# A change to a kernel

A Trainium2 kernel in raw Bass. Each change is traced through the code before it is run; then its result is given, and at the end why.

## The inputs

From the reference program:

~~~python
kernel_name = 'mk_decoder_preln_d2_seqx_r8_6b60b1'
~~~

The reference program's inputs, by name, type and shape:

~~~text
x: float32 [8, 256, 128]
ctx_1024: float32 [8, 256, 128]
L0_attn_Wq: float32 [128, 128]
L0_attn_Wk: float32 [128, 8]
L0_attn_Wv: float32 [128, 8]
L0_attn_Wo: float32 [128, 128]
L0_xattn_Wq: float32 [128, 128]
L0_xattn_bq: float32 [128]
L0_xattn_Wk: float32 [128, 128]
L0_xattn_bk: float32 [128]
L0_xattn_Wv: float32 [128, 128]
L0_xattn_bv: float32 [128]
L0_xattn_Wo: float32 [128, 128]
L0_xattn_bo: float32 [128]
L0_ffn_router_w: float32 [8, 128]
L0_ffn_w1: float32 [8, 512, 128]
L0_ffn_b1: float32 [8, 512]
L0_ffn_w2: float32 [8, 128, 512]
L0_ffn_b2: float32 [8, 128]
L1_attn_in_proj_w: float32 [384, 128]
L1_attn_in_proj_b: float32 [384]
L1_attn_out_proj_w: float32 [128, 256]
L1_attn_out_proj_b: float32 [128]
L1_attn_dyn_w: float32 [240, 128]
L1_attn_dyn_b: float32 [240]
L1_xattn_w_q: float32 [128, 128]
L1_xattn_w_kv: float32 [128, 256]
L1_xattn_w_proj: float32 [128, 128]
L1_xattn_w_rel: float32 [1, 16]
L1_ffn_scale: float32 [128]
L1_ffn_centroids: float32 [8, 128]
L1_ffn_up_w: float32 [8, 128, 512]
L1_ffn_down_w: float32 [8, 256, 128]
~~~

## The kernel

This version passes the check below. Parts that the changes do not touch are left out, as marked.

~~~python
from contextlib import ExitStack, contextmanager
import concourse.bass as bass
from concourse import mybir
F32 = mybir.dt.float32
BF16 = mybir.dt.bfloat16
F32R = mybir.dt.float32r
I32 = mybir.dt.int32
ALU = mybir.AluOpType
ACT = mybir.ActivationFunctionType
AX = mybir.AxisListType
P = 128
B, S, D = 8, 256, 128
H, HD = 16, 8
TILES = B * S // P
HALVES = S // P
LN_EPS = 1e-5
RMS_EPS = 1e-6
SCALE = HD ** -0.5
RSQRT_SEED = 1597463007.0
QUAD = 4
NQUAD = H // QUAD
SLOTS = 6
ROWS_QK = SLOTS * HD
ROW_REL = ROWS_QK
ROWS_MAX = 96
ROW_M = 96
ROWS_ALL = 98
VW = HD + 1
VCOLS = H * VW + 32
STACKS = 3
VBUFS = 4
SBANKS = 3
@contextmanager
def phase_semaphores(nc, name):
    taken = []
    def sem(nm):
        taken.append(nc.alloc_semaphore(f"{name}_{nm}"))
        return taken[-1]
    yield sem
    with nc.Block() as block:
        @block.gpsimd
        def _(pool):
            nc.clear_and_free_semaphores(taken)
def newton_rsqrt(eng, done, base, var, gain, eps, y, t):
    k = 0
    def step(ins):
        nonlocal k
        ins.then_inc(done, 1)
        k += 1
        eng.wait_ge(done, base + k)
    step(eng.tensor_scalar(t[0], var, gain, eps, ALU.mult, ALU.add))
    step(eng.tensor_scalar(y.bitcast(I32), t[0].bitcast(I32), -0.5, RSQRT_SEED, ALU.mult, ALU.add))
    for last in (False, True):
        step(eng.tensor_tensor(t[1], y, y, ALU.mult))
# ... lines 55 to 63 left out
NEWTON_STEPS = 12
SCORES_LAG = 6
TICK = (
# ... lines 67 to 69 left out
    (4, "xnt", 2, 0), (5, "read_xnt", 2, 0),
    (6, "qk", 2, 0), (7, "load", 1, 0), (7, "read_qk", 2, 0),
    (7, "pv", -2, 3), (8, "ot", -2, 1),
    (9, "v", 2, 0), (10, "read_v", 2, 0),
# ... lines 74 to 81 left out
    def add(kind, v, k=0):
        if 0 <= v < n:
            out.append((kind, v, k))
# ... lines 85 to 101 left out
def attention_phase(nc, name, x_all, ident, layers, ctxT, scratch, stackQ, stackK, Vp, first_load=None):
    n = B * len(layers)
    with ExitStack() as ctx:
        def sb(nm, shape, dt):
            return ctx.enter_context(nc.sbuf_tensor(f"{name}_{nm}", shape, dt))
        def ps(nm, shape):
            return ctx.enter_context(nc.psum_tensor(f"{name}_{nm}", shape, F32))
# ... lines 109 to 113 left out
        xn = sb("xn", [P, HALVES, D], F32)
# ... lines 115 to 130 left out
        W = []
# ... lines 132 to 155 left out
        s_w = sem("s_w")
# ... lines 157 to 168 left out
        s_xnT = sem("s_xnT")
        s_qk_mm = sem("s_qk_mm")
        s_qk = sem("s_qk")
        s_part = sem("s_part")
        s_parts = sem("s_parts")
        s_spill = sem("s_spill")
# ... lines 175 to 194 left out
        STEPS = attention_steps(n)
        n_w = sum(4 + (4 if i in biased else 0) for i in range(len(layers))) - 4
        def layer(v):
            return layers[v // B]
        def head_of(v, h):
            return 0 if layer(v)["mqa"] else h
        def loaded(v, half):
            shared = sum(layer(u)["mqa"] for u in range(v + 1))
            return 32 * (v + 1) - (16 * shared if half else 0)
        def stats(v):
            return min(v + 1, 2) + max(v - B + 1, 0)
        def stat_tiles(v):
            return {0: (0, HALVES), 1: (HALVES, TILES - HALVES)}.get(v, (HALVES * (v % B), HALVES))
        def misc_of(k):
            return miscB if k == 0 else miscA
        def kvT(v):
            if layer(v)["ctx"]:
                return ctxT[:, (v % B) * S:(v % B + 1) * S]
            return xnT[v % 2][:, :]
        block = ctx.enter_context(nc.Block())
        @block.sync
        def _(sp):
# ... lines 217 to 222 left out
            for lay, w in zip(layers, W):
                for k in ("wq", "wk", "wv", "wo"):
                    sp.dma_start(w[k][:, :], lay[k]).then_inc(s_w0 if w is W[0] else s_w, 16)
                if "bq" in w:
                    for k in ("bq", "bk", "bv"):
                        sp.dma_start(w[k][:, :], lay[k]).then_inc(s_w, 16)
                    sp.dma_start(w["bo"][:, 0, :], lay["bo"].partition_broadcast(P)).then_inc(s_w, 16)
            if first_load:
                sp.dma_start(ctxT[:, :], first_load["ctxT"]).then_inc(s_ctx, 16)
            if rel is not None:
                sp.wait_ge(s_rel, 9)
                for qk, at, src in ((0, 0, relrow[:, 0:3, :]), (1, 3, relrow[:, 0:3, :]),
                                    (0, 3, relrow[:, 4:5, :].to_broadcast([H, 3, S])),
                                    (1, 0, relrow[:, 3:4, :].to_broadcast([H, 3, S]))):
                    sp.dma_start(rel_scratch[qk, at:at + 3].rearrange("c h q -> h c q"), src).then_inc(s_rel_w, 16)
                sp.wait_ge(s_rel_w, 16 * 5)
                for i in range(STACKS):
                    for qk, dst in ((0, stackQ[i]), (1, stackK[i])):
                        sp.dma_start(dst[ROW_REL:ROW_REL + 6, :, :], rel_scratch[qk]).then_inc(s_relrows, 16)
            def load(v):
                if v >= STACKS:
                    sp.wait_ge(s_scores, H * (v - STACKS + 1))
                elif first_load:
                    sp.wait_ge(s_zeros, 2 * (v + 1))
                sp.wait_ge(s_spill, 96 * (v + 1))
                for half in range(2):
                    lo = half * H // 2
                    sp.dma_start(stackQ[v % STACKS][0:ROWS_QK, lo:lo + H // 2, :],
                                 scratch[v % 2, 0].rearrange("s (d h) q -> (s d) h q", h=H)[:, lo:lo + H // 2, :])\
                        .then_inc(s_load[half], 16)
                    if layer(v)["mqa"]:
                        nk = 1 - half
                    else:
                        nk = H // 2
                    if nk:
                        sp.dma_start(stackK[v % STACKS][0:ROWS_QK, lo:lo + nk, :],
                                     scratch[v % 2, 1].rearrange("s (d h) q -> (s d) h q", h=H)[:, lo:lo + nk, :])\
                            .then_inc(s_load[half], 16)
            for kind, v, k in STEPS:
                if kind == "read_qk":
                    sp.wait_ge(s_parts, v + 1)
                    if v >= 2:
                        sp.wait_ge(s_load[0], loaded(v - 2, 0))
                        sp.wait_ge(s_load[1], loaded(v - 2, 1))
                    parts = parts_[v % 2]
                    for qk, groups in ((0, ((0, 1, 3), (1, 1, 2), (2, 1, 1))), (1, ((0, 3, 1), (0, 2, 1), (0, 1, 1)))):
                        slot = 0
                        for part, many, times in groups:
                            src = parts[:, part:part + many, qk, :]
                            if times > 1:
                                src = parts[:, part:part + 1, qk, :].to_broadcast([P, times, S])
                            m = many * times
                            sp.dma_start(scratch[v % 2, qk, slot:slot + m].rearrange("s p q -> p s q"), src)\
                                .then_inc(s_spill, 16)
                            slot += m
                elif kind == "load":
                    load(v)
                elif kind == "read_negm":
                    sp.wait_ge(s_mlo, v + 1)
                    for c in range(2):
                        sp.dma_start(stackQ[v % STACKS][ROW_M + c:ROW_M + c + 1, :, :], mparts[:, c, :])\
                            .then_inc(s_mrows, 16)
        def cut(eng, v):
            qk32, parts = qk32_[v % 2], parts_[v % 2]
            eng.wait_ge(s_qk, v + 1)
            if v >= 1:
                eng.wait_ge(s_parts, v)
            if v >= 2:
                eng.wait_ge(s_spill, 96 * (v - 1))
            eng.tensor_tensor(parts[:, 1, :, :], qk32[:, :, :], parts[:, 0, :, :], ALU.subtract).then_inc(s_part, 1)
            eng.tensor_tensor(r32[:, :, :], qk32[:, :, :], parts[:, 0, :, :], ALU.subtract).then_inc(s_part, 1)
            eng.wait_ge(s_part, 2 * v + 2)
            eng.tensor_tensor(parts[:, 2, :, :], r32[:, :, :], parts[:, 1, :, :], ALU.subtract).then_inc(s_parts, 1)
        @block.gpsimd
        def _(pool):
            if first_load:
                pool.memset(ident[:, :], 0.0).then_inc(s_ident, 1)
                pool.wait_ge(s_ident, 1)
                pool.affine_select(out=ident[:, :], in_=ident[:, :], compare_op=ALU.not_equal, fill=1.0,
                                   base=0, pattern=[[-1, P]], channel_multiplier=1).then_inc(s_ident, 1)
                for t in Vp:
                    pool.memset(t[:, :, :], 1.0).then_inc(s_vones, 1)
            if rel is not None:
                pool.iota(pos[:, :], [[1, S]], base=0, channel_multiplier=0,
                          allow_small_or_imprecise_dtypes=True).then_inc(s_rel, 1)
            b1 = B * biased[0] if biased else 0
            for kind, v, k in STEPS:
                if kind == "stat" and v > 0:
                    lo, m = stat_tiles(v)
                    pool.wait_ge(s_stat, stats(v))
                    if v >= B:
                        pool.wait_ge(s_norm, v - B + 1)
                    newton_rsqrt(pool, s_newton, NEWTON_STEPS * (stats(v) - 1), mv[:, lo:lo + m, 1], 1.0, LN_EPS,
                                 rstd[:, lo:lo + m], [t[:, 0:m] for t in nt])
                elif kind == "read_qk":
                    cut(pool, v)
                    if v // B in biased:
                        xt = x_all[:, 2 * (v % B):2 * (v % B) + 2, :]
                        bo = W[v // B]["bo"][:, :, :].to_broadcast([P, HALVES, D])
                        if v == b1:
                            pool.wait_ge(s_bo, 1)
                        pool.wait_ge(s_norm, v + 1)
                        pool.tensor_tensor(xt, xt, bo, ALU.add).then_inc(s_xbias, 1)
                    if first_load and 1 <= v <= STACKS:
                        pool.wait_ge(s_parts, v + 1)
                        pool.memset(stackK[v - 1][ROW_M:ROWS_ALL, :, :], 1.0).then_inc(s_kones, 1)
                        pool.wait_ge(s_kones, v)
        @block.scalar
        def _(act):
            for kind, v, k in STEPS:
                if kind == "read_xnt":
                    act.wait_ge(s_xnT_mm, v + 1)
                    act.activation(xnT[v % 2][:, :], miscA[:, 0:S], ACT.Copy).then_inc(s_xnT, 1)
                    if v == 0:
                        for i in biased:
                            act.wait_ge(s_w, 16 * n_w)
                            if first_load:
                                act.wait_ge(s_ident, 2)
                            act.activation(W[i]["bvw"][:, :], ident[:, :], ACT.Identity, bias=W[i]["bv"][:, 0:1], scale=0.0)\
                                .then_inc(s_bvw, 1)
                elif kind == "read_qk":
                    act.wait_ge(s_qk_mm, v + 1)
                    qk32, parts = qk32_[v % 2], parts_[v % 2]
                    if v >= 2:
                        act.wait_ge(s_parts, v - 1)
                        act.wait_ge(s_spill, 96 * (v - 1))
                    w = W[v // B]
                    if "bq" in w:
                        if v == B * biased[0]:
                            act.wait_ge(s_w, 16 * n_w)
                        for c, bias in ((0, w["bq"]), (1, w["bk"])):
                            act.activation(qk32[:, c, :], miscB[:, c * S:(c + 1) * S], ACT.Identity, bias=bias[:, 0:1])
                            ins = act.activation(parts[:, 0, c, :], miscB[:, c * S:(c + 1) * S], ACT.Identity, bias=bias[:, 0:1])
                    else:
                        act.activation(qk32[:, :, :].rearrange("p a b -> p (a b)"), miscB[:, :], ACT.Copy)
                        ins = act.activation(parts[:, 0, :, :].rearrange("p a b -> p (a b)"), miscB[:, :], ACT.Copy)
                    ins.then_inc(s_qk, 1)
                elif kind == "read_v":
                    act.wait_ge(s_v_mm, v + 1)
                    if v == 0 and first_load:
                        act.wait_ge(s_vones, VBUFS)
                    if v >= VBUFS:
                        act.wait_ge(s_pv, NQUAD * (v - VBUFS + 1))
                    nh = 1 if layer(v)["mqa"] else H
                    act.activation(
                        Vp[v % VBUFS][:, :, 0:nh * VW].rearrange("p k (h w) -> p k h w", w=VW)[:, :, :, 0:HD],
                        miscB[:, 0:2 * P].rearrange("p (k c) -> p k c", k=2)[:, :, 0:nh * HD].rearrange("p k (h w) -> p k h w", w=HD),
                        ACT.Copy).then_inc(s_v, 1)
                elif kind == "scores":
                    m = H * v + k
                    act.wait_ge(s_scores, m + 1)
                    q = m // QUAD
                    if k % QUAD == 0 and q >= 2:
                        act.wait_ge(s_pv, q - 1)
                    act.activation(prob[q % 2][:, m % QUAD, :, :].rearrange("p b c -> p (b c)"),
                                   scoresP[m % SBANKS][:, :, :].rearrange("p b c -> p (b c)"),
                                   ACT.Exp, scale=SCALE).then_inc(s_exp, 1)
                elif kind == "ot":
                    act.wait_ge(s_pv, NQUAD * v + 2 * k + 2)
                    if v >= 1:
                        act.wait_ge(s_fin_mm, 2 * (v - 1) + k + 1)
                    act.activation(oT[k][:, :, :].rearrange("p a b -> p (a b)"),
                                   outP[:, :, :].rearrange("p a b -> p (a b)"), ACT.Copy).then_inc(s_oT, 1)
                elif kind == "read_ont":
                    act.wait_ge(s_ont_mm, v + 1)
                    if v >= 1:
                        act.wait_ge(s_out_mm, v)
                    act.activation(onT[:, :], miscA[:, 0:S], ACT.Copy).then_inc(s_onT, 1)
        @block.vector
        def _(dve):
            def clear(i):
                if first_load:
                    for t in (stackQ[i], stackK[i]):
                        dve.memset(t[0:ROW_M, :, :].rearrange("p h q -> p (h q)").bitcast(F32), 0.0).then_inc(s_zeros, 1)
# ... lines 397 to 400 left out
                def step(ins):
                    nonlocal k
                    ins.then_inc(s_rel, 1)
                    k += 1
                    dve.wait_ge(s_rel, k)
# ... lines 406 to 484 left out
        def _(pe):
            if first_load:
                pe.wait_ge(s_ident, 2)
            for kind, v, k in STEPS:
                if kind == "xnt":
# ... lines 490 to 492 left out
                    elif v >= 1:
                        pe.wait_ge(s_xnT, v)
                    if v == 1 and biased:
                        w = W[biased[0]]
# ... lines 497 to 502 left out
                elif kind == "qk":
                    pe.wait_ge(s_xnT, v + 1)
                    if v >= 4:
                        pe.wait_ge(s_on, 2 * (v - 4) + 1)
# ... lines 507 to 510 left out
                    if v == B:
                        pe.wait_ge(s_w, 16 * n_w)
                    if first_load and layer(v)["ctx"]:
                        pe.wait_ge(s_ctx, 16)
# ... lines 515 to 517 left out
                elif kind == "v":
                    pe.wait_ge(s_qk, v + 1)
                    nv = HD if layer(v)["mqa"] else D
                    for c in range(HALVES):
# ... lines 522 to 538 left out
                elif kind == "negm":
# ... lines 540 to 542 left out
                    else:
                        pe.wait_ge(s_xnT, min(v + 3, n))
                    for c in range(HALVES):
                        ins = pe.transpose(miscA[0:H, c * P:(c + 1) * P], mx[v % 2][:, c, :], ident[:, :])
# ... lines 547 to 574 left out
                elif kind == "fin":
# ... lines 576 to 581 left out
                    else:
                        pe.wait_ge(s_xnT, min(v + 5, n))
                        pe.wait_ge(s_mlo, min(v + 2, n))
                    for c in range(HALVES):
# ... lines 586 to 602 left out
def attention_buffers(nc):
    with ExitStack() as ctx:
        def sb(nm, shape, dt):
            return ctx.enter_context(nc.sbuf_tensor(nm, shape, dt))
        yield ([sb(f"stackQ{i}", [ROWS_ALL, H, S], BF16) for i in range(STACKS)],
               [sb(f"stackK{i}", [ROWS_ALL, H, S], BF16) for i in range(STACKS)],
               [sb(f"Vp{i}", [P, HALVES, VCOLS], F32) for i in range(VBUFS)])
CHUNKS = 4
CT = TILES // CHUNKS
CN = CT * P
E = 8
# ... lines 614 to 626 left out
        self.s_xnT = sem("s_xnT")
def norm_stats(dve, n, x_all):
    for c in range(CHUNKS):
        for i in range(CT * c, CT * c + CT):
            dve.bn_stats(n.bn[:, i, :], x_all[:, i, :]).then_inc(n.s_bn, 1)
        dve.wait_ge(n.s_bn, CT * (c + 1))
        for i in range(CT * c, CT * c + CT):
            ins = dve.bn_aggr(n.mv[:, i, :], n.bn[:, i, :])
        ins.then_inc(n.s_stat, 1)
FIRST = slice(0, CT)
REST = slice(CT, TILES)
def roots(pool, n, k, var, eps, out):
    newton_rsqrt(pool, n.s_newton, NEWTON_STEPS * k, var, 1.0, eps, out, [t[:, 0:var.shape[1]] for t in n.nt])
def norm_roots(pool, n, k, tiles):
    pool.wait_ge(n.s_stat, tiles.stop // CT)
    roots(pool, n, k, n.mv[:, tiles, 1], LN_EPS, n.rstd[:, tiles])
def norm_turn(pe, n, c, src, ident):
    pe.wait_ge(n.s_norm, c + 1)
    if c >= 2:
        pe.wait_ge(n.s_xnT, c - 1)
    for i in range(CT):
        ins = pe.transpose(n.turnP[c % 2][:, i * P:(i + 1) * P], src(i), ident[:, :])
    ins.then_inc(n.s_turn, 1)
def norm_copy(act, n, c):
    act.wait_ge(n.s_turn, c + 1)
    act.activation(n.xnT[:, c * CN:(c + 1) * CN], n.turnP[c % 2][:, :], ACT.Copy).then_inc(n.s_xnT, 1)
def ffn_phase(nc, name, x_all, ident, gated, experts, router, rms_scale, gate_scratch, out=None):
    n_up = 4
    n_down = 2 if gated else 4
    w_cols = experts.shape[2]
    M_COLS = (n_up + n_down) * P
    with ExitStack() as ctx:
        def sb(nm, shape, dt=F32):
            return ctx.enter_context(nc.sbuf_tensor(f"{name}_{nm}", shape, dt))
        def ps(nm, shape):
            return ctx.enter_context(nc.psum_tensor(f"{name}_{nm}", shape, F32))
# ... lines 663 to 665 left out
        xn = acc[:, :].rearrange("p (t d) -> p t d", d=D)
# ... lines 667 to 673 left out
        first = sb("first", [P, TILES, E])
# ... lines 675 to 677 left out
        at = sb("at", [P, TILES, 1])
# ... lines 679 to 716 left out
        s_spill = sem("s_spill")
# ... lines 718 to 738 left out
        U = 2 * CHUNKS
        PAIRS = E // 2
        def past(i, u, k=0, per_unit=1):
            return i * (U * per_unit) + (u + 2) * per_unit + k + 1
        def rms_roots(pool, g, k, tiles):
            pool.tensor_tensor(ms[:, tiles], n.mv[:, tiles, 1], n.rstd[:, tiles], ALU.mult).then_inc(s_ms, 1)
            pool.wait_ge(s_ms, 2 * g + 1)
            pool.tensor_tensor(ms[:, tiles], ms[:, tiles], n.rstd[:, tiles], ALU.mult).then_inc(s_ms, 1)
            pool.wait_ge(s_ms, 2 * g + 2)
            roots(pool, n, k, ms[:, tiles], RMS_EPS, rms[:, tiles])
        block = ctx.enter_context(nc.Block())
        @block.sync
        def _(sp):
            sp.dma_start(rT[:, :], router).then_inc(s_in, 16)
            if gated:
                sp.dma_start(scale_b[:, :], rms_scale.partition_broadcast(P)).then_inc(s_in, 16)
            for e in range(2):
                sp.dma_start(wts[e][:, :], experts[e]).then_inc(s_wts[e], 16)
            sp.wait_ge(s_gT, 1)
            sp.dma_start(gate_scratch, gT[:, :]).then_inc(s_spill, 16)
            sp.wait_ge(s_spill, 16)
            by_expert = gate_scratch.rearrange("(t e) p -> e t p", e=E)
            for e in range(2):
                sp.dma_start(gb[e][:, :, :], by_expert[e].partition_broadcast(P)).then_inc(s_gb[e], 16)
            with sp.Fori(0, PAIRS - 1) as i:
                for e in range(2):
                    sp.wait_ge(s_split[e], i + 1)
                    sp.dma_start(wts[e][:, :], experts[bass.ds(i * 2 + 2 + e, 1), :, :].rearrange("o p n -> p (o n)"))\
                        .then_inc(s_wts[e], 16)
                for e in range(2):
                    sp.wait_ge(s_y, past(i, CHUNKS * e + CHUNKS - 1))
                    sp.dma_start(gb[e][:, :, :], by_expert[bass.ds(i * 2 + 2 + e, 1), :, :]
                                 .rearrange("o t p -> (o t) p").partition_broadcast(P)).then_inc(s_gb[e], 16)
            if out is not None:
                for c in range(CHUNKS):
                    sp.wait_ge(s_x, c + 1)
                    tiles = slice(CT * c, CT * (c + 1))
                    sp.dma_start(out.rearrange("(t p) d -> p t d", p=P)[:, tiles, :], x_all[:, tiles, :]).then_inc(s_out, 16)
                sp.wait_ge(s_out, 16 * CHUNKS)
        @block.gpsimd
        def _(pool):
# ... lines 780 to 789 left out
            if gated:
                rms_roots(pool, 1, 3, REST)
            def columns(part):
                return slice(0, n_up * P) if part == 0 else slice(n_up * P, M_COLS)
            def split(e, part, k):
                cols = columns(part)
                one_b = one[:, :].to_broadcast([P, cols.stop - cols.start])
                pool.tensor_tensor(whi[e][:, cols], wts[e][:, cols], one_b, ALU.mult).then_inc(s_whi, 1)
                pool.wait_ge(s_whi, k)
                finish(e, part)
            def finish(e, part):
                cols = columns(part)
                ins = pool.tensor_tensor(wlo[e][:, cols], wts[e][:, cols], whi[e][:, cols].bitcast(F32), ALU.subtract)
                if part == 1 and not gated:
                    ins = pool.tensor_copy(bias[e][:, :], wts[e][:, M_COLS:w_cols])
                if part == 1:
                    ins.then_inc(s_split[e], 1)
# ... lines 807 to 810 left out
            if gated:
                for c in range(CHUNKS):
                    xt = x_all[:, CT * c:CT * c + CT, :]
                    pool.wait_ge(s_xh, c + 1)
                    pool.tensor_tensor(xt, xt, xn[:, CT * c:CT * c + CT, :], ALU.add).then_inc(s_skip, 1)
                pool.wait_ge(s_skip, CHUNKS)
                pool.wait_ge(n.s_norm, CHUNKS)
# ... lines 818 to 820 left out
            def add_up(i, u):
                cols = slice((u % CHUNKS) * CN, (u % CHUNKS + 1) * CN)
                pool.wait_ge(s_y, past(i, u))
                pool.wait_ge(s_acc, past(i, u - 2))
                pool.tensor_tensor(acc[:, cols], acc[:, cols], y[u % 2][:, :], ALU.add).then_inc(s_acc, 1)
# ... lines 826 to 840 left out
        def _(act):
            act.sem_inc(s_hi, 2 * n_down)
            if gated:
                act.sem_inc(s_sg, 2 * n_down)
            if gated:
                act.wait_ge(s_in, 32)
                act.activation(rT2[:, :], rT[:, :], ACT.Square).then_inc(s_rT2, 1)
            for e in range(2):
                act.wait_ge(s_wts[e], 16)
                act.activation(whi[e][:, :], wts[e][:, 0:M_COLS], ACT.Copy).then_inc(s_whi0, 1)
            def turned(c):
                cols = slice(c * CN, (c + 1) * CN)
                act.wait_ge(n.s_turn, c + 1)
                act.activation(n.xnT[:, cols], n.turnP[c % 2][:, :], ACT.Copy)
                act.activation(xhi[:, cols], n.turnP[c % 2][:, :], ACT.Copy).then_inc(n.s_xnT, 1)
            for c in range(CHUNKS):
                turned(c)
            def unit(i, u):
                if gated:
                    for k in range(n_down):
                        act.wait_ge(s_up, i * (U * n_up) + u * n_up + 2 * k + 1)
                        act.wait_ge(s_h, past(i, u - 1, k, n_down))
                        act.activation(sg[k][:, :], hP[2 * k][:, :], ACT.Silu).then_inc(s_sg, 1)
                for k in range(n_down):
                    if gated:
                        act.wait_ge(s_h, past(i, u, k, n_down))
                    else:
                        e = u // CHUNKS
                        act.wait_ge(s_up, i * (U * n_up) + u * n_up + k + 1)
                        act.wait_ge(s_lo, past(i, u, k - 2, n_down))
                        act.activation(h32[k % 2][:, :], hP[k][:, :], ACT.Gelu, bias=bias[e][:, k:k + 1])
                    if k == 0:
                        act.wait_ge(s_down, past(i, u - 2))
                    if gated:
                        act.activation(hhi[u % 2][:, k, :], h32[k % 2][:, :], ACT.Copy).then_inc(s_hi, 1)
                    else:
                        act.activation(hhi[u % 2][:, k, :], hP[k][:, :], ACT.Gelu, bias=bias[e][:, k:k + 1])\
                            .then_inc(s_hi, 1)
            unit(0, 0)
            if gated:
                act.wait_ge(n.s_norm, CHUNKS)
                for i in range(TILES):
                    if i:
                        act.wait_ge(s_sq, i)
                    act.activation(sq[:, :], xs[:, i, :], ACT.Square, accum_out=nx[:, i, :]).then_inc(s_sq, 1)
            else:
                act.wait_ge(s_route, ROUTE_TWO)
                act.activation(g2[:, :, :], best2[:, :, :], ACT.Exp).then_inc(s_ed, 1)
            for u in range(1, U):
                unit(0, u)
            with act.Fori(1, PAIRS) as i:
                for u in range(U):
                    unit(i, u)
        @block.vector
        def _(dve):
# ... lines 896 to 900 left out
            def norm(cs, k):
                for c in cs:
                    dve.wait_ge(n.s_newton, NEWTON_STEPS * (k + 1))
                    dve.wait_ge(n.s_stat, c + 1)
                    for i in range(CT * c, CT * c + CT):
                        ins = dve.tensor_scalar(xn[:, i, :], x_all[:, i, :], n.mv[:, i, 0:1], n.rstd[:, i:i + 1],
                                                ALU.subtract, ALU.mult)
                    ins.then_inc(s_xh if gated else n.s_norm, 1)
            def rms_norm(cs, k):
                for c in cs:
                    dve.wait_ge(s_in, 32)
                    dve.wait_ge(n.s_newton, NEWTON_STEPS * (k + 1))
                    dve.wait_ge(s_xh, c + 1)
                    for i in range(CT * c, CT * c + CT):
                        ins = dve.scalar_tensor_tensor(out=xs[:, i, :], in0=xn[:, i, :], scalar=rms[:, i:i + 1],
                                                       in1=scale_b[:, :], op0=ALU.mult, op1=ALU.mult)
                    ins.then_inc(n.s_norm, 1)
            def cut_tokens(cs):
                for c in cs:
                    cols = slice(c * CN, (c + 1) * CN)
                    dve.wait_ge(n.s_xnT, c + 1)
                    dve.tensor_tensor(xlo[:, cols], n.xnT[:, cols], xhi[:, cols].bitcast(F32), ALU.subtract)\
                        .then_inc(s_xlo, 1)
# ... lines 924 to 938 left out
            def route():
                k = 0
                def step(ins):
                    nonlocal k
                    ins.then_inc(s_route, 1)
                    k += 1
                    dve.wait_ge(s_route, k)
                full = [P, TILES, E]
                io = iota[:, :, :].to_broadcast(full)
                def first_of(values, extreme, reduce, onehot):
                    step(dve.tensor_reduce(extreme[:, :, :], values[:, :, :], AX.X, reduce))
                    step(dve.tensor_tensor(t8[:, :, :], values[:, :, :], extreme[:, :, :].to_broadcast(full), ALU.is_equal))
                    step(dve.scalar_tensor_tensor(out=t8[:, :, :], in0=t8[:, :, :], scalar=-float(E), in1=io,
                                                  op0=ALU.mult, op1=ALU.add))
                    step(dve.tensor_reduce(at[:, :, :], t8[:, :, :], AX.X, ALU.min))
                    step(dve.tensor_scalar(at[:, :, :], at[:, :, :], float(E), None, ALU.add))
                    ins = dve.tensor_tensor(onehot[:, :, :], io, at[:, :, :].to_broadcast(full), ALU.is_equal)
                    if onehot is gates:
                        ins.then_inc(s_gates, 1)
                    else:
                        step(ins)
# ... lines 960 to 968 left out
                else:
# ... lines 970 to 981 left out
                    step(dve.tensor_tensor(second[:, :, :], second[:, :, :], g2[:, :, :].to_broadcast(full), ALU.mult))
                    dve.tensor_tensor(gates[:, :, :], first[:, :, :], second[:, :, :], ALU.add).then_inc(s_gates, 1)
            def cut(i, u):
                if gated:
                    for k in range(n_down):
                        dve.wait_ge(s_sg, past(i, u, k, n_down))
                        dve.wait_ge(s_up, i * (U * n_up) + u * n_up + 2 * k + 2)
                        dve.wait_ge(s_lo, past(i, u - 1, k, n_down))
                        dve.tensor_tensor(h32[k][:, :], hP[2 * k + 1][:, :], sg[k][:, :], ALU.mult).then_inc(s_h, 1)
                for k in range(n_down):
                    dve.wait_ge(s_hi, past(i, u, k, n_down))
                    dve.tensor_tensor(hlo[u % 2][:, k, :], h32[k % 2][:, :], hhi[u % 2][:, k, :].bitcast(F32),
                                      ALU.subtract).then_inc(s_lo, 1)
            def combine(i, u):
                e, c = divmod(u % U, CHUNKS)
                if u >= 0 and c == 0:
                    dve.wait_ge(s_gb[e], i * 16 + 16)
                gate = gb[e][:, CT * c:CT * c + CT, :].rearrange("p t q -> p (t q)")
                dve.wait_ge(s_down, past(i, u))
                dve.wait_ge(s_acc, past(i, u - 2))
                if gated:
                    dve.tensor_tensor(y[u % 2][:, :], yP[u % 2][:, :], gate, ALU.mult).then_inc(s_y, 1)
                else:
                    dve.scalar_tensor_tensor(out=y[u % 2][:, :], in0=yP[u % 2][:, :], scalar=bias[e][:, n_up:n_up + 1],
                                             in1=gate, op0=ALU.add, op1=ALU.mult).then_inc(s_y, 1)
# ... lines 1007 to 1025 left out
        def _(pe):
            pe.sem_inc(s_down, 2)
            def product(dst, e, blk, hi, lo, start, stop):
                cols = slice(blk * P, (blk + 1) * P)
                pe.matmul(dst, whi[e][:, cols], hi, start=start, stop=False)
                pe.matmul(dst, whi[e][:, cols], lo, start=False, stop=False)
                return pe.matmul(dst, wlo[e][:, cols], hi, start=False, stop=stop)
# ... lines 1033 to 1045 left out
            def down(i, u):
                pe.wait_ge(s_y, past(i, u - 2))
                for k in range(n_down):
                    pe.wait_ge(s_lo, past(i, u, k, n_down))
                    ins = product(yP[u % 2][:, :], u // CHUNKS, n_up + k, hhi[u % 2][:, k, :], hlo[u % 2][:, k, :],
                                  k == 0, k == n_down - 1)
                ins.then_inc(s_down, 1)
            src = (lambda c, i: xs[:, CT * c + i, :]) if gated else (lambda c, i: xn[:, CT * c + i, :])
            norm_turn(pe, n, 0, lambda i: src(0, i), ident)
            pe.wait_ge(n.s_xnT, 1)
            pe.wait_ge(s_xlo, 1)
            up(0, 0)
            for c in range(1, CHUNKS):
                norm_turn(pe, n, c, lambda i: src(c, i), ident)
            pe.wait_ge(n.s_xnT, CHUNKS)
            pe.wait_ge(s_in, 32 if gated else 16)
            if gated:
# ... lines 1063 to 1073 left out
            pe.wait_ge(s_gates, 1)
            pe.transpose(n.turnP[0][:, 0:P], gates[:, :, :].rearrange("p t e -> p (t e)"), ident[:, :]).then_inc(s_gT_mm, 1)
            if gated:
                down(0, 0)
# ... lines 1078 to 1084 left out
            def back(c):
                pe.wait_ge(s_acc, past(PAIRS - 1, U - CHUNKS + c))
                if c >= 2:
                    pe.wait_ge(s_x, c - 1)
                for i in range(CT):
                    j = CT * c + i
                    ins = pe.transpose(n.turnP[c % 2][:, i * P:(i + 1) * P], acc[:, j * P:(j + 1) * P], ident[:, :])
                ins.then_inc(s_back, 1)
# ... lines 1093 to 1100 left out
ROUTE_TWO = 15
T = B
TAPS = 15
def across_phase(nc, name, x_all, ident, w_in, b_in, w_dyn, b_dyn, w_out, b_out):
    with ExitStack() as ctx:
        def sb(nm, shape, dt=F32):
            return ctx.enter_context(nc.sbuf_tensor(f"{name}_{nm}", shape, dt))
        def ps(nm, shape):
            return ctx.enter_context(nc.psum_tensor(f"{name}_{nm}", shape, F32))
        sem = ctx.enter_context(phase_semaphores(nc, name))
        n = Norm(sb, ps, sem)
        xn = [sb(f"xn{i}", [P, CT, D]) for i in range(2)]
# ... lines 1113 to 1139 left out
        s_w = sem("s_w")
# ... lines 1141 to 1144 left out
        s_vT = sem("s_vT")
# ... lines 1146 to 1170 left out
        HT = T // 2
        GROUPS = 2 * HALVES
        def pooled(m):
            return (m - T) // 2 if m >= T and m % 2 else None
        def group(g):
            half, j = divmod(g, 2)
            return half, range(HT * j, HT * (j + 1))
        def outD(m):
            return n.turnP[m % 2][:, 0:H * TAPS]
        def vTP(c):
            return (attP, convP)[c % 2][0].rearrange("p t d -> p (t d)")
        block = ctx.enter_context(nc.Block())
        @block.sync
        def _(sp):
            sp.dma_start(win[:, :], w_in).then_inc(s_w, 16)
            sp.dma_start(bv[:, :], b_in[2 * D:].rearrange("(p o) -> p o", o=1)).then_inc(s_w, 16)
            sp.dma_start(wdyn[:, :], w_dyn).then_inc(s_w, 16)
            sp.dma_start(bin_b[:, :], b_in.partition_broadcast(P)).then_inc(s_w, 16)
            sp.dma_start(bdyn_b[:, :], b_dyn.partition_broadcast(P)).then_inc(s_w, 16)
            sp.dma_start(wout[:, :, :], w_out.rearrange("(c k) n -> k c n", k=P)).then_inc(s_w, 16)
            sp.dma_start(bout_b[:, 0, :], b_out.partition_broadcast(P)).then_inc(s_w, 16)
        @block.gpsimd
        def _(pool):
            norm_roots(pool, n, 0, FIRST)
            norm_roots(pool, n, 1, REST)
            pool.wait_ge(s_w, 112)
            pool.wait_ge(n.s_norm, CHUNKS)
            pool.tensor_tensor(x_all[:, :, :], x_all[:, :, :], bout_b[:, :, :].to_broadcast([P, TILES, D]), ALU.add)\
                .then_inc(s_xb, 1)
            def tap_less_max(half):
                pool.wait_ge(s_tmax, half + 1)
                pool.wait_ge(s_dyn, T * (half + 1))
                pool.tensor_tensor(taps[half][:, :, :], taps[half][:, :, :],
                                   tstat[:, :, :].to_broadcast([P, T * H, TAPS]), ALU.subtract).then_inc(s_tsub, 1)
            def tap_norm(half):
                pool.wait_ge(s_trec, half + 1)
                pool.wait_ge(s_texp, half + 1)
                rec = trec[half][:, :, :, :].rearrange("p t h o -> p (t h) o").to_broadcast([P, T * H, TAPS])
                pool.tensor_tensor(taps[half][:, :, :], taps[half][:, :, :], rec, ALU.mult).then_inc(s_taps, 1)
            def convolve(g):
                half, ts = group(g)
                pool.wait_ge(s_taps, half + 1)
                pool.wait_ge(s_qkv, T * (half + 1))
                tap = taps[half][:, :, :].rearrange("p (t h) k -> p t h k", h=H)
                for t in ts:
                    m = half * T + t
                    if m >= 2:
                        pool.wait_ge(s_conv, m - 1)
                    w = tap[:, t, :, T - 1 - t:2 * T - 1 - t].rearrange("p h (s o) -> p s h o", o=1)
                    pool.tensor_tensor(cproduct[m % 2][:, :, :].rearrange("p s (h d) -> p s h d", d=HD),
                                       qkv[half][:, :, 2 * D:].rearrange("p s (h d) -> p s h d", d=HD),
                                       w.to_broadcast([P, T, H, HD]), ALU.mult).then_inc(s_cprod, 1)
            tap_less_max(0)
            tap_norm(0)
            tap_less_max(1)
            def score_products(g):
                for m in range(HT * g, HT * (g + 1)):
                    if pooled(m) is not None:
                        half, t = divmod(m, T)
                        pool.wait_ge(s_qkv, T * (half + 1))
                        if pooled(m) >= 2:
                            pool.wait_ge(s_score, m - HT + 1)
                        q = qkv[half][:, t:t + 1, 0:D].to_broadcast([P, T, D])
                        pool.tensor_tensor(pproduct[pooled(m) % 2][:, :, :], q, qkv[half][:, :, D:2 * D], ALU.mult)\
                            .then_inc(s_pprod, 1)
            convolve(0)
            tap_norm(1)
            for g in range(1, GROUPS):
                score_products(g)
                convolve(g)
        @block.scalar
        def _(act):
            for c in range(CHUNKS):
                norm_copy(act, n, c)
            act.wait_ge(s_w, 112)
            for c in range(CHUNKS):
                act.wait_ge(s_vT_mm, c + 1)
                act.activation(vT[:, c * CN:(c + 1) * CN], vTP(c), ACT.Identity, bias=bv[:, 0:1]).then_inc(s_vT, 1)
            def tap_exp(half):
                act.wait_ge(s_tsub, half + 1)
                tap = taps[half][:, :, :].rearrange("p a b -> p (a b)")
                act.activation(tap, tap, ACT.Exp).then_inc(s_texp, 1)
            def convolved(g):
                half, j = divmod(g, 2)
                act.wait_ge(s_conv, HT * (g + 1))
                act.activation(cat[half][:, HT * j:HT * (j + 1), 1, :], convP[g % 2], ACT.Copy).then_inc(s_convn, 1)
            def score_exp(g):
                half, ts = group(g)
                act.wait_ge(s_amax, 2 * g + 2)
                flat = score[half][:, ts.start:ts.stop, :, :].rearrange("p a b c -> p (a b c)")
                act.activation(flat, flat, ACT.Exp, scale=SCALE).then_inc(s_aexp, 1)
            def turned(ms):
                for m in ms:
                    act.wait_ge(s_cat_mm, m + 1)
                    if m >= 2:
                        act.wait_ge(s_out_mm, m - 1)
                    act.activation(catT[m % 2][:, :, :], catP[m % 2], ACT.Copy).then_inc(s_cat, 1)
            tap_exp(0)
            tap_exp(1)
            for g in range(GROUPS + 2):
                if g >= 2:
                    turned(range(HT * (g - 2), HT * (g - 1)))
                if g < GROUPS:
                    score_exp(g)
                    convolved(g)
        @block.vector
        def _(dve):
            norm_stats(dve, n, x_all)
            for c in range(CHUNKS):
                dve.wait_ge(n.s_newton, NEWTON_STEPS * min(c + 1, 2))
                dve.wait_ge(n.s_stat, c + 1)
                if c >= 2:
                    dve.wait_ge(n.s_turn, c - 1)
                for i in range(CT):
                    j = CT * c + i
                    ins = dve.tensor_scalar(xn[c % 2][:, i, :], x_all[:, j, :], n.mv[:, j, 0:1], n.rstd[:, j:j + 1],
                                            ALU.subtract, ALU.mult)
                ins.then_inc(n.s_norm, 1)
            dve.wait_ge(s_w, 112)
            def projected(m):
                half, t = divmod(m, T)
                dve.wait_ge(s_in_mm, m + 1)
                dve.tensor_tensor(qkv[half][:, t, :], inP[m % 2][:, :], bin_b[:, :], ALU.add).then_inc(s_qkv, 1)
            def tap_logits(m):
                half, t = divmod(m, T)
                dve.wait_ge(s_dyn_mm, m + 1)
                flat = taps[half][:, :, :].rearrange("p (t h) k -> p t (h k)", h=H)
                dve.tensor_tensor(flat[:, t, :], outD(m), bdyn_b[:, :], ALU.add).then_inc(s_dyn, 1)
            def tap_max(half):
                dve.wait_ge(s_dyn, T * (half + 1))
                if half:
                    dve.wait_ge(s_tsub, 1)
                dve.tensor_reduce(tstat[:, :, :], taps[half][:, :, :], AX.X, ALU.max).then_inc(s_tmax, 1)
            def tap_sum(half):
                dve.wait_ge(s_texp, half + 1)
                flat = trec[half][:, :, :, :].rearrange("p t h o -> p (t h) o")
                dve.tensor_reduce(flat, taps[half][:, :, :], AX.X, ALU.add).then_inc(s_tsum, 1)
                dve.wait_ge(s_tsum, half + 1)
                dve.reciprocal(flat, flat).then_inc(s_trec, 1)
            def scores(m):
# ... lines 1311 to 1318 left out
                else:
                    q = qkv[half][:, t:t + 1, 0:D].to_broadcast([P, T, D])
                    src = product[m % 2]
                    dve.tensor_tensor(src[:, :, :], q, qkv[half][:, :, D:2 * D], ALU.mult).then_inc(s_prod, 1)
                    dve.wait_ge(s_prod, sum(pooled(i) is None for i in range(m + 1)))
                dve.tensor_reduce(score[half][:, t, :, :], src[:, :, :].rearrange("p s (h d) -> p s h d", d=HD),
                                  AX.X, ALU.add).then_inc(s_score, 1)
            def less_max(g):
                half, ts = group(g)
                ts = slice(ts.start, ts.stop)
                by_source = score[half][:, ts, :, :].rearrange("p t s h -> p t h s")
                dve.wait_ge(s_score, HT * (g + 1))
                dve.tensor_reduce(astat[half][:, ts, 0, :].rearrange("p t (h o) -> p t h o", o=1), by_source, AX.X, ALU.max)\
                    .then_inc(s_amax, 1)
                dve.wait_ge(s_amax, 2 * g + 1)
                dve.tensor_tensor(score[half][:, ts, :, :], score[half][:, ts, :, :],
                                  astat[half][:, ts, :, :].to_broadcast([P, HT, T, H]), ALU.subtract).then_inc(s_amax, 1)
            def weight_sum(g):
                half, ts = group(g)
                rec = arec[half][:, ts.start:ts.stop, :, :]
                by_source = score[half][:, ts.start:ts.stop, :, :].rearrange("p t s h -> p t h s")
                dve.tensor_reduce(rec, by_source, AX.X, ALU.add).then_inc(s_asum, 1)
                dve.wait_ge(s_asum, g + 1)
                dve.reciprocal(rec, rec).then_inc(s_arec, 1)
            def weigh(m):
                half, t = divmod(m, T)
                dve.wait_ge(s_aexp, m // HT + 1)
                if m >= 2:
                    dve.wait_ge(s_att, m - 1)
                w = score[half][:, t, :, :].rearrange("p s (h o) -> p s h o", o=1)
                dve.tensor_tensor(wproduct[m % 2][:, :, :].rearrange("p s (h d) -> p s h d", d=HD),
                                  qkv[half][:, :, 2 * D:].rearrange("p s (h d) -> p s h d", d=HD),
                                  w.to_broadcast([P, T, H, HD]), ALU.mult).then_inc(s_weigh, 1)
            def normalise(g):
                half, ts = group(g)
                dve.wait_ge(s_att, HT * (g + 1))
                dve.wait_ge(s_arec, g + 1)
                dve.tensor_tensor(cat[half][:, ts.start:ts.stop, 0, :].rearrange("p t (h d) -> p t h d", d=HD),
                                  attP[g % 2].rearrange("p t (h d) -> p t h d", d=HD),
                                  arec[half][:, ts.start:ts.stop, :, :].to_broadcast([P, HT, H, HD]), ALU.mult)\
                    .then_inc(s_attn, 1)
            def residual(g):
                for m in range(HT * g, HT * (g + 1)):
                    half, t = divmod(m, T)
                    dve.wait_ge(s_out_mm, m + 1)
                    if m == 0:
                        dve.wait_ge(s_xb, 1)
                    xt = x_all[:, HALVES * t + half, :]
                    dve.tensor_tensor(xt, outP[m % 2], xt, ALU.add).then_inc(s_x, 1)
# ... lines 1368 to 1375 left out
            tap_max(1)
            for g in range(GROUPS + 2):
                for t in range(HT):
                    if g < GROUPS:
                        scores(HT * g + t)
                    if 1 <= g <= GROUPS:
                        weigh(HT * (g - 1) + t)
                    if g >= 2 and t == 0:
                        normalise(g - 2)
                    if g >= 2 and t == 2:
                        residual(g - 2)
                if g < GROUPS:
                    less_max(g)
                if g == 0:
                    tap_sum(1)
                elif g <= GROUPS:
                    weight_sum(g - 1)
        @block.tensor
        def _(pe):
            def into(m):
                half, t = divmod(m, T)
                at = (HALVES * t + half) * P
                if m >= 2:
                    pe.wait_ge(s_qkv, m - 1)
                pe.matmul(inP[m % 2][:, :], n.xnT[:, at:at + P], win[:, :], start=True, stop=True).then_inc(s_in_mm, 1)
            norm_turn(pe, n, 0, lambda i: xn[0][:, i, :], ident)
            pe.wait_ge(s_w, 112)
            pe.wait_ge(n.s_xnT, 1)
            into(0)
            into(1)
            for c in range(1, CHUNKS):
                norm_turn(pe, n, c, lambda i: xn[c % 2][:, i, :], ident)
            for c in range(CHUNKS):
                pe.wait_ge(n.s_xnT, c + 1)
                if c >= 2:
                    pe.wait_ge(s_vT, c - 1)
                pe.matmul(vTP(c), win[:, 2 * D:], n.xnT[:, c * CN:(c + 1) * CN], start=True, stop=True).then_inc(s_vT_mm, 1)
            pe.wait_ge(s_vT, CHUNKS)
            for m in range(HALVES * T):
                half, t = divmod(m, T)
                at = (HALVES * t + half) * P
                if m >= 2:
                    pe.wait_ge(s_dyn, m - 1)
                pe.matmul(outD(m), vT[:, at:at + P], wdyn[:, :], start=True, stop=True).then_inc(s_dyn_mm, 1)
                if m + 2 < HALVES * T:
                    into(m + 2)
            pe.wait_ge(s_dyn, HALVES * T)
            def add_up(dst, product, ready, m, done, taken):
                g = m // HT
                if m % HT == 0 and g >= 2:
                    pe.wait_ge(taken, g - 1)
                pe.wait_ge(ready, m + 1)
                for s in range(T):
                    ins = pe.matmul(dst[g % 2][:, m % HT, :], ident[:, :], product[m % 2][:, s, :],
                                    start=(s == 0), stop=(s == T - 1))
                ins.then_inc(done, 1)
            def turn(m):
                half, t = divmod(m, T)
                g = m // HT
                pe.wait_ge(s_attn, g + 1)
                pe.wait_ge(s_convn, g + 1)
                if m >= 2:
                    pe.wait_ge(s_cat, m - 1)
                for c in range(2):
                    ins = pe.transpose(catP[m % 2][:, c, :], cat[half][:, t, c, :], ident[:, :])
                ins.then_inc(s_cat_mm, 1)
            def output(m):
                pe.wait_ge(s_cat, m + 1)
                if m >= 2:
                    pe.wait_ge(s_x, m - 1)
                for c in range(2):
                    ins = pe.matmul(outP[m % 2], catT[m % 2][:, c, :], wout[:, c, :], start=(c == 0), stop=(c == 1))
                ins.then_inc(s_out_mm, 1)
            def outputs(ms):
                turn(ms[0])
                for m in ms:
                    if m + 1 in ms:
                        turn(m + 1)
                    output(m)
# ... lines 1455 to 1462 left out
def build_decoder(nc, a, out):
    with ExitStack() as ctx:
        def sb(name, shape, dt=F32):
            return ctx.enter_context(nc.sbuf_tensor(name, shape, dt))
        x_all = sb("x_all", [P, TILES, D])
        ident = sb("ident", [P, P])
        ctxT = sb("ctxT_sb", [P, B * S])
        part_scratch = nc.dram_tensor("part_scratch", [2, 2, SLOTS, P, S], BF16, kind="Internal").ap()
        rel_scratch = nc.dram_tensor("rel_scratch", [2, 6, H, S], BF16, kind="Internal").ap()
        gate_scratch = nc.dram_tensor("gate_scratch", [TILES * E, P], F32, kind="Internal").ap()
# ... lines 1473 to 1475 left out
        relative = {k: a[f"relative_{k}"] for k in ("wq", "wk", "wv", "wo", "w_rel")}
        attention_phase(nc, "self_cross", x_all, ident,
                        [{**shared, "mqa": True, "ctx": False}, {**cross, "mqa": False, "ctx": True}],
                        ctxT, part_scratch, stackQ, stackK, Vp, first_load={"x": a["x"], "ctxT": a["ctxT"]})
# ... lines 1480 to 1486 left out
def kernel(**inputs):
# ... lines 1488 to 1491 left out
    def by_dim(w):
        return w.reshape(-1, H, HD).transpose(0, 2, 1).reshape(-1, D)
    def blocks(w):
        e, k, n = w.shape
        return w.reshape(e, k // P, P, n).transpose(0, 2, 1, 3).reshape(e, P, -1)
    w_kv = i["L1_xattn_w_kv"]
    arrays = {
        "x": i["x"].reshape(-1, D), "ctxT": i["ctx_1024"].reshape(-1, D).T,
        "shared_wq": by_dim(i["L0_attn_Wq"]), "shared_wk": by_dim(np.tile(i["L0_attn_Wk"], (1, H))),
# ... lines 1501 to 1518 left out
    aps = {k: nc.dram_tensor(k, v.shape, mybir.dt.from_np(v.dtype), kind="ExternalInput").ap() for k, v in arrays.items()}
    out = nc.dram_tensor("out", (B * S, D), F32, kind="ExternalOutput").ap()
# ... lines 1521 to 1524 left out
~~~

## The check

Each version is built for the chip and then run in the instruction-level simulator with its race detector on. The run must end, and the outputs must be finite and agree with the reference within bounds. A version can fail by a data race, a semaphore race, a deadlock, NaN or inf, wrong values, a read of memory that it has not written, or a refusal by the build. The simulator fills memory that was never written with NaN and refuses most reads of bytes that still belong to an earlier tile.

## Change 1, to the kernel above

~~~diff
--- before.py
+++ after.py
@@ -21,6 +21,7 @@
 NQUAD = H // QUAD
 SLOTS = 6
 ROWS_QK = SLOTS * HD
+PART_SLOTS = (((0, 1, 3), (1, 2, 3)), ((3, 1, 2), (0, 4, 2)), ((5, 1, 1), (2, 1, 1)))
 ROW_REL = ROWS_QK
 ROWS_MAX = 96
 ROW_M = 96
@@ -260,21 +261,18 @@
                             .then_inc(s_load[half], 16)
             for kind, v, k in STEPS:
                 if kind == "read_qk":
-                    sp.wait_ge(s_parts, v + 1)
                     if v >= 2:
                         sp.wait_ge(s_load[0], loaded(v - 2, 0))
                         sp.wait_ge(s_load[1], loaded(v - 2, 1))
                     parts = parts_[v % 2]
-                    for qk, groups in ((0, ((0, 1, 3), (1, 1, 2), (2, 1, 1))), (1, ((0, 3, 1), (0, 2, 1), (0, 1, 1)))):
-                        slot = 0
-                        for part, many, times in groups:
-                            src = parts[:, part:part + many, qk, :]
+                    for part, (made, count) in enumerate(((s_qk, v + 1), (s_part, 2 * v + 1), (s_parts, v + 1))):
+                        sp.wait_ge(made, count)
+                        for qk, (first, step, times) in enumerate(PART_SLOTS[part]):
+                            src = parts[:, part:part + 1, qk, :]
                             if times > 1:
-                                src = parts[:, part:part + 1, qk, :].to_broadcast([P, times, S])
-                            m = many * times
-                            sp.dma_start(scratch[v % 2, qk, slot:slot + m].rearrange("s p q -> p s q"), src)\
-                                .then_inc(s_spill, 16)
-                            slot += m
+                                src = src.to_broadcast([P, times, S])
+                            to = scratch[v % 2, qk, first:first + step * (times - 1) + 1:step]
+                            sp.dma_start(to.rearrange("s p q -> p s q"), src).then_inc(s_spill, 16)
                 elif kind == "load":
                     load(v)
                 elif kind == "read_negm":
@@ -1240,12 +1238,16 @@
                 convolve(g)
         @block.scalar
         def _(act):
-            for c in range(CHUNKS):
-                norm_copy(act, n, c)
-            act.wait_ge(s_w, 112)
-            for c in range(CHUNKS):
+            def v_copy(c):
                 act.wait_ge(s_vT_mm, c + 1)
                 act.activation(vT[:, c * CN:(c + 1) * CN], vTP(c), ACT.Identity, bias=bv[:, 0:1]).then_inc(s_vT, 1)
+            norm_copy(act, n, 0)
+            act.wait_ge(s_w, 112)
+            v_copy(0)
+            for c in range(1, CHUNKS):
+                norm_copy(act, n, c)
+            for c in range(1, CHUNKS):
+                v_copy(c)
             def tap_exp(half):
                 act.wait_ge(s_tsub, half + 1)
                 tap = taps[half][:, :, :].rearrange("p a b -> p (a b)")
@@ -1403,17 +1405,21 @@
             pe.wait_ge(n.s_xnT, 1)
             into(0)
             into(1)
-            for c in range(1, CHUNKS):
-                norm_turn(pe, n, c, lambda i: xn[c % 2][:, i, :], ident)
-            for c in range(CHUNKS):
+            def v_into(c):
                 pe.wait_ge(n.s_xnT, c + 1)
                 if c >= 2:
                     pe.wait_ge(s_vT, c - 1)
                 pe.matmul(vTP(c), win[:, 2 * D:], n.xnT[:, c * CN:(c + 1) * CN], start=True, stop=True).then_inc(s_vT_mm, 1)
-            pe.wait_ge(s_vT, CHUNKS)
+            v_into(0)
+            for c in range(1, CHUNKS):
+                norm_turn(pe, n, c, lambda i: xn[c % 2][:, i, :], ident)
             for m in range(HALVES * T):
                 half, t = divmod(m, T)
-                at = (HALVES * t + half) * P
+                tile = HALVES * t + half
+                at = tile * P
+                if m in range(0, 2 * (CHUNKS - 1), 2):
+                    v_into(m // 2 + 1)
+                pe.wait_ge(s_vT, tile // CT + 1)
                 if m >= 2:
                     pe.wait_ge(s_dyn, m - 1)
                 pe.matmul(outD(m), vT[:, at:at + P], wdyn[:, :], start=True, stop=True).then_inc(s_dyn_mm, 1)
~~~

### Trace

1. Hunks in diff order.
 - `PART_SLOTS`: new constant, a (first, step, times) triple per part and qk.
 - SP `read_qk`: spills go part by part into `scratch[v % 2, qk, ...]`, waiting in turn on `s_qk`, `s_part`, `s_parts`; all increment `s_spill`.
 - Across phase, ACT: `v_copy(0)` moves ahead of `norm_copy` 1..3, and `v_copy` 1..3 follow them (`n.turnP`, `n.xnT`, `vT`, `s_vT`).
 - Across phase, PE: `v_into(0)` comes before `norm_turn` 1..3, and `v_into(1..3)` go inside the m loop at m = 0, 2, 4. `pe.wait_ge(s_vT, CHUNKS)` before the loop becomes `pe.wait_ge(s_vT, tile // CT + 1)` inside it.

2. Do the slots still form the same products? The old Q slots 0..5 held parts 0,0,0,1,1,2 and the old K slots held 0,1,2,0,1,0. In the new code part 0 goes to Q 0:3:1 and K 1:6:2 = {1,3,5}. Part 1 goes to Q 3:5:1 and K 0:5:4 = {0,4}. Part 2 goes to Q 5 and K 2. K becomes 1,0,2,0,1,0. The pairs are Q0K1, Q0K0, Q0K2, Q1K0, Q1K1, Q2K0, the same six. Every slot is written once. `ROWS_MAX = 96` and `ROWS_QK = 48` cover all slots, so the order only changes the summation order.

3. Are shapes and counts kept? The source is [P, 1, S], broadcast to [P, times, S]; the destination, rearranged, is [P, times, S]. There are three parts times two qk, so six DMAs and 96 increments, matching `96 * (v + 1)` in `load`.

4. Is each part written before its DMA? For part 0, the last activation increments `s_qk` to v+1, and the Trainium skill's PSUM page describes the ScalarE queue as strict FIFO. For part 1, `cut` increments `s_part` to 2v+1 with the write of `parts[:, 1]` and to 2v+2 with `r32`. Both are pool instructions in sequence, and each core does its share of the first before the second, so 2v+1 means the parts write has finished. Part 2 waits `s_parts` at v+1. All three are covered.

5. Can a buffer be overwritten early, now that `s_parts` is waited last? `load(v - 1)` precedes `read_qk` v in the printed TICK and waits `s_spill` 96v, so spills of v start after all spills of v-1 have landed. Scratch half v % 2 was last read by load v-2, and both `s_load` waits stay in front. ACT and pool at v+2 wait `s_spill` 96(v+1), which needs all six DMAs of v. For v = 2, pool waits 96; early part-0 spills of v = 2 start only above 192, so they cannot stand in for missing ones. The attention hunk closes here.

6. Across phase, deadlock check. ACT: copy 0, `s_w` 112, `v_copy(0)` waits `s_vT_mm` 1. PE: turn 0, `into(0)`, `into(1)`, `v_into(0)` gives that increment before turn 1. Turn 2 needs `n.s_xnT` 1, and turn 3 needs `n.s_xnT` 2, from `norm_copy(1)`. At m = 2 `s_vT` must reach 2; `v_copy(1)` needs `s_vT_mm` 2, issued at m = 0, and copies 2 and 3, whose turns are already issued. No cycle appears.

7. Are the operands of the m loop ready? `CT` = 16/4 = 4. m = 0, 1 use tiles 0, 2 (`s_vT` 1). m = 2, 3 use tiles 4, 6 (`s_vT` 2). m = 4, 5 use tiles 8, 10 (3). m = 6, 7 use tiles 12, 14 (4). `into(2)` at m = 0 reads `xnT` tile 4, covered by `v_into(1)` waiting `n.s_xnT` 2. `into(4)` at m = 2 reads tile 8, covered by `v_into(2)`; `into(6)` at m = 4 reads tile 12, covered by `v_into(3)`. `vTP(2)` reuses `attP[0]` after `s_vT` 1, and `vTP(3)` reuses `convP[0]` after 2. By m = 6 all four copies are done, before `add_up` uses those banks.

8. Is the destination of the m loop free? `outD(m)` is `n.turnP[m % 2][:, 0:H * TAPS]`, columns 0..239 of the same PSUM tile that `norm_turn` fills. Its last contents are turn 2 in `turnP[0]` and turn 3 in `turnP[1]`. ACT reads them in `norm_copy(2)` (raises `s_xnT` to 3) and `norm_copy(3)` (raises it to 4). In the old code `v_into` of c = 3 waited `n.s_xnT` 4 and PE waited `s_vT` 4 before any `outD`.

9. New waits in front of `outD(0)`: turn 3 waited `n.s_norm` 4 and `n.s_xnT` 2. `v_into(1)` waits `n.s_xnT` 2. The loop waits `s_vT` 1, met by `v_copy(0)`, which ACT runs before even `norm_copy(1)`. `m >= 2` is false. Does `s_norm` 4 imply copy 2? DVE for c = 3 waits only `n.s_turn` 2 and the statistics, so it does not. Nothing puts `norm_copy(2)`'s read of `turnP[0]` before the matmul's `start=True` write to columns 0..239.

10. For m = 1, tile 2 again needs only `s_vT` 1, and `into(2)` waits `s_qkv` at 1 at most, so `outD(1)` may write `turnP[1]` while `norm_copy(3)` has yet to read turn 3. `into(2)` has m = 2 and waits `s_qkv` 1, raised by DVE after `s_in_mm`; DVE never waits for ACT's copies there either. At m = 2, `s_vT` 2 finally implies copies 2 and 3, since ACT issues them before `v_copy(1)`, but both writes have already gone out.

11. On a schedule where PE moves ahead, ACT's `norm_copy(2)` would put tap logits into `xnT`. With overlap in time it is a PE write against an ACT read in one bank, which the Trainium skill's PSUM page gives as a collision that the hardware neither stalls nor arbitrates. In either case the accesses are unordered.

12. Weighing: the spill hunk and the operand readiness of the across hunk hold. The fault is the lost protection of `turnP` at m = 0 and m = 1, an unordered pair on every schedule, which a race detector should report before any output is compared. Wrong values are only the second consequence. The forecast is a data race on PSUM.

Verdict before the run: it fails with a data race (chance of passing: 4 in 100).

### Result

The version failed with a data race.

~~~text
PsumBankConflict: PSUM bank conflict (core 0): PE WRITE(across_turnP0) and the earlier Activation READ(across_turnP0) both use PSUM bank 0, partitions 0-31, and nothing orders them: the earlier instruction is Activation instruction #656 and engine PE is only synchronized with Activation instructions through #655.
Prior Instruction I-7638 : ACT Activation wait:S[across_s_turn]>=3 out=[dt.float32@across_xnT_set+1024:[[2048, 128], [1, 512]]] in=[dt.float32@across_turnP0_set:[[512, 128], [1, 512]], 0, 1, 0] func=ActivationFunctionType.Copy  update:S[across_s_xnT]++1
Current Instruction I-8066 :  PE Matmult wait:S[across_s_vT]>=1 out=[dt.float32@across_turnP0_set:[[512, 128], [1, 240]]] in=[dt.float32@across_wdyn_set:[[240, 128], [1, 240]], dt.float32@across_vT_set:[[2048, 128], [1, 128]]] start_tensor_calc=True stop_tensor_calc=True tile_size=(128, 128) tile_position=(0, 0)  update:S[across_s_dyn_mm]++1
~~~

## Trying a fix

Steps 8 to 10 found this. I-8066 is `outD(0)`, which waits for `s_vT` 1; I-7638, instruction #656, is `norm_copy(2)`, raising `s_xnT` to 3. PE is synchronized through #655 only. `outD(1)` against `norm_copy(3)` is the same slip and needs `s_xnT` 4.

~~~diff
--- before.py
+++ after.py
@@ -1421,4 +1421,6 @@
                     v_into(m // 2 + 1)
                 pe.wait_ge(s_vT, tile // CT + 1)
+                if m < 2:
+                    pe.wait_ge(n.s_xnT, CHUNKS - 1 + m)
                 if m >= 2:
                     pe.wait_ge(s_dyn, m - 1)
~~~

`outD(0)` now waits for `n.s_xnT` 3 and `outD(1)` for 4, so both reads of `turnP` end before the writes. Turns 2 and 3 are already issued and `norm_copy` 2 and 3 wait only for `s_turn`, so no cycle arises. Later writes follow through queue order and `s_dyn`. The interleaved `v_into` order stays. The remaining risk is a hidden fault in left-out lines or in the later attention phase; it weighs little. Chance of passing: 90 in 100.

The patched version passed the check.

The pass confirms that the waits for 3 and 4 order both copies before the writes, without a deadlock in the simulator; the patched version was not run on a chip. The patch cures the fault. It gives up the overlap of `outD(0)` with `norm_copy(2)` and of `outD(1)` with `norm_copy(3)`, which was the fault itself. It also holds back what PE issues behind these waits, such as `into(2)`, which does not need copy 2. No run tested the spill hunk alone.

## Why change 1 failed

The rule, from the Trainium skill's PSUM page, is that two engines on one bank and quadrant must be ordered. Before the change, `v_into` for c = 3 and `pe.wait_ge(s_vT, CHUNKS)` stood ahead of the loop and supplied that order. A chip is exposed as well: the hardware neither stalls nor arbitrates, so an overlap raises an error and can corrupt data. Whether they overlap on a chip was not run.

The trace in hindsight. Steps 8 and 9 decided it and hold: `outD(m)` shares `n.turnP` with the turns, and the waits before `outD(0)` do not reach copy 2. The m = 1 pair of step 10 is not in the message, as the run stopped at the first; the code shows it, and the patched version closes it too. The pass agrees, in the simulator, with steps 2 to 7 on the spill slots, operand readiness and absence of deadlock. Step 5 leaned on `attention_steps`, partly left out, though the printed `TICK` entries support it. The wrong-data outcome of step 11 was not seen in a run.

To carry over. When a blanket wait before a loop is split into per-item waits and the copies are reordered, check what the old wait also protected: here the PSUM tile being written still had an earlier reader on ScalarE, so count the waits for the destination as well as for the operands.
